# A change to a kernel

A Trainium2 kernel in raw Bass. Each change is traced through the code before it is run; then its result is given, and at the end why.

## The inputs

From the reference program:

~~~python
kernel_name = 'mk_seq_preln_d2_jaxref_r4_3c6320'
~~~

The reference program's inputs, by name, type and shape:

~~~text
L0_attn_x: float32 [16, 512, 256]
L0_attn_Wq: float32 [256, 256]
L0_attn_bq: float32 [256]
L0_attn_Wk: float32 [256, 256]
L0_attn_Wv: float32 [256, 256]
L0_attn_bv: float32 [256]
L0_attn_Wo: float32 [256, 256]
L0_attn_bo: float32 [256]
L0_ffn_w1_w: float32 [1024, 256]
L0_ffn_w1_s: float32 [1024]
L0_ffn_w2_w: float32 [1024, 256]
L0_ffn_w2_s: float32 [1024]
L0_ffn_h1_w: float32 [1024, 1024]
L0_ffn_h1_s: float32 [1024]
L0_ffn_h2_w: float32 [1024, 1024]
L0_ffn_h2_s: float32 [1024]
L0_ffn_w3_w: float32 [256, 1024]
L0_ffn_w3_s: float32 [256]
L1_attn_w_q: float32 [256, 256]
L1_attn_b_q: float32 [256]
L1_attn_w_k: float32 [256, 256]
L1_attn_b_k: float32 [256]
L1_attn_w_v: float32 [256, 256]
L1_attn_b_v: float32 [256]
L1_attn_w_out: float32 [256, 256]
L1_attn_b_out: float32 [256]
L1_ffn_weight: float32 [256, 256]
L1_ffn_aux_weight1: float32 [256, 256]
L1_ffn_aux_weight2: float32 [256, 256]
L1_ffn_bias: float32 [256]
~~~

## The kernel

This version passes the check below. Parts that the changes do not touch are left out, as marked.

~~~python
from collections import namedtuple
from contextlib import ExitStack
import numpy as np
import concourse.bass as bass
from concourse import mybir
F32 = mybir.dt.float32
F32R = mybir.dt.float32r
U16 = mybir.dt.uint16
I32 = mybir.dt.int32
ALU = mybir.AluOpType
ACT = mybir.ActivationFunctionType
AX = mybir.AxisListType
P = 128
D = 256
KD = D // P
HID = 1024
KH = HID // P
S = 512
NB = S // P
T = 16
HEAD = 16
HT = S // 2
HB = HT // P
PAIRS = KH // 2
SLOTS = 4
WHOLES = 2
RING = 4
EPS = 1e-5
LOOK = 2048
SQUARED = 768
SQ = 32
STATS = {"ln_stats": 3, "ln_pow": 1}
ADDS = {
# ... lines 34 to 48 left out
    "DNO": {"xn_ready": NB},
    "T": {"turned": 1, "xt_hi_ready": 2, "xt_lo_ready": 2},
    "AKV": {"att_fill": 1, "k_silu": 1, "phik_ready": 1},
    "AQ": {"att_fill": 2, "phiq_hi": 2, "phiq_ready": 2},
# ... lines 53 to 71 left out
RING_OF = {"": "att_fill", "a": "att_fill", "n": "att_fill", "c": "att_fill", "d": "ffn_fill"}
NOT_SEMAPHORES = {"ffn_fill", "att_fill", "a_tile"}
LATE = "ln_stats ln_pow xn_ready key_bias bias_added turned xt_hi_ready xt_lo_ready v_hi_ready z_hi_ready row_max exp_bias prob_hi_ready inverse tanh_done out_ready".split()
def own_name(name, who):
    return "late_" + name if who == "d" and name in LATE else name
def added(step):
    kind, number, who = step
    adds = ADDS[f"{kind}{number}" if kind in ("FOLD", "TAKE") else kind]
    return {RING_OF[who] if name == "att_fill" else own_name(name, who): n for name, n in adds.items()}
def steps_from(plan):
    steps = []
    for word in plan.split():
        who, _, name = word.rpartition(":")
        kind = name.rstrip("0123456789")
        digits = name[len(kind):]
        steps.append((kind, int(digits) if digits else 0, who))
    return steps
PLAN = steps_from("""
# ... lines 90 to 93 left out
def only(*whose):
    return [s for s in PLAN if s[2] in whose]
CHECKED = ["w12", "h1", "h2", "w3"]
def total(steps):
    out = {}
    for s in steps:
        for name, n in added(s).items():
            out[name] = out.get(name, 0) + n
    return out
LOOKS = [2 * KD * HID // LOOK, KH * HID // LOOK, KH * HID // LOOK, KH * D // LOOK]
Own = namedtuple("Own", "ring own xn turned xt qz kv_b values prob_t cq sm")
class Counts:
    def __init__(self, start, rate=None, it=None):
        self.now, self.rate, self.it = dict(start), rate or {}, it
        self.seen = {}
    def value(self, name, k=0):
        v = self.now.get(name, 0) + k
        r = self.rate.get(name, 0)
        return v if self.it is None or not r else self.it * r + v
    def bank(self, ring, k):
        v = self.now.get(ring, 0) + k
        n, r = v // RING + 1, self.rate.get(ring, 0) // RING
        return v % RING, (n if self.it is None or not r else self.it * r + n)
    def ago(self, ring, kind, j, late=False):
        return self.seen[kind, j, late].get(ring, 0) - self.now.get(ring, 0)
    def ahead(self, step):
        self.seen[step[0], step[1], step[2] == "d"] = dict(self.now)
        for name, n in added(step).items():
            self.now[name] = self.now.get(name, 0) + n
STAGE_OF = {"AST": "A", "BST": "B", "CST": "C", "DST": "C"}
def stage_of(step):
    return "E" if step[2] == "d" else STAGE_OF[step[0]]
def before(value):
    return None if isinstance(value, int) and value <= 1 else value - 1
PROLOGUE = steps_from("""
    a:AST a:ANO a:AB PREP a:T a:AKV0 SCALE a:AKV1 a:AKV2 a:AKV3 a:AS a:AQ a:AM LOOK00 a:AO
    n:BST0 LOOK01 n:BNO0 n:BT0 CHECK0""")
FIRST = steps_from("""
# ... lines 132 to 134 left out
BODY = PLAN
LAST = steps_from("""
    U0 U1 U2 U3 G0 G1 G2 G3 H0 H1 BST1 BNO1 H2 H3 BT1 W0 U0 U1 U2 U3 G0 G1 G2 G3 H0 H1 c:CST c:CNO H2 c:T H3 c:CB W1""")
TAIL = steps_from("""
# ... lines 139 to 141 left out
def build(nc, a):
    with ExitStack() as ctx:
        def sb(name, shape, dt=F32):
            return ctx.enter_context(nc.sbuf_tensor(name, shape, dt))
        def sem(name):
            return ctx.enter_context(nc.semaphore(name))
        banks = {r: [ctx.enter_context(nc.psum_tensor(f"{r}_{b}", [P, 512], F32)) for b in range(RING)]
# ... lines 149 to 156 left out
        def hi_lo(name, shape):
            return [sb(f"{name}_{part}", shape, F32R) for part in ("hi", "lo")]
# ... lines 159 to 185 left out
        xn = sb("xn", [P, NB, D])
        silu_q = xn[:].rearrange("p (k b) d -> p k (b d)", k=KD)
        xt = hi_lo("xt", [P, KD, S])
        qz_hi = sb("qz_hi", [P, KD, S], F32R)
        turned_at = -(-nc.sbuf_base // 32) * 32
        qz = [qz_hi, sb("qz_lo", [P, KD, S], F32R)]
        turned = nc.alloc_sbuf_tensor_at("turned", [P, KD, S], F32, offset=turned_at)
        kv_b = sb("kv_b", [P, NB, D])
        m_parts = sb("m_parts", [P, 2, KD, D], F32R)
# ... lines 195 to 213 left out
        raw_q, raw_k, raw_v, raw_out = (x[:, 2 + n // 2, 2 * (n % 2):2 * (n % 2) + 2, :] for n in range(4))
        raw_f, raw_a1, raw_a2, t1 = (staged[:, n] for n in range(4))
        bk_wide, bv_wide = (raw_a1[:, n].rearrange("p (k n) -> p k n", k=KD) for n in range(KD))
        late_squares = kv_b[:].rearrange("p a d -> p (a d)")
        def late(name, shape, at, dt=F32R):
            return nc.alloc_sbuf_tensor_at(f"late_{name}", shape, dt, offset=late_at + 4 * at)
        late_xn = late("xn", [P, NB, D], 0, F32)
        late_kv_b = late("kv_b", [P, NB, D], NB * D, F32)
        late_xt, late_qz, late_values = ([late(f"{name}_{part}", shape, (2 + 2 * n + k) * NB * D)
                                          for k, part in enumerate(("hi", "lo"))]
                                         for n, (name, shape) in enumerate((("xt", [P, KD, S]), ("qz", [P, KD, S]),
                                                                            ("values", [P, NB, D]))))
        late_turned = late("turned", [P, KD, S], 5 * NB * D, F32)
        late_prob_t = [late(f"prob_t_{part}", [P, NB, P], 8 * NB * D + n * NB * P) for n, part in enumerate(("hi", "lo"))]
        early = Own("att_fill", "", xn, turned, xt, qz, kv_b, values, prob_t, cq, sm)
        own_of = {"a": early, "c": early, "": early, "n": early,
                  "d": Own("ffn_fill", "late_", late_xn, late_turned, late_xt, late_qz, late_kv_b, late_values, late_prob_t, late_cq, late_sm)}
        full = {r: [sem(f"{r}_full{b}") for b in range(RING)] for r in banks}
        taken = {r: [sem(f"{r}_taken{b}") for b in range(RING)] for r in banks}
        names = sorted({n for increments in ADDS.values() for n in increments} - NOT_SEMAPHORES) + ["late_" + n for n in LATE]
        s = {n: sem(n) for n in names}
        x_loaded, x_stored = [sem(f"x_loaded{n}") for n in range(SLOTS)], sem("x_stored")
        a_loaded, c_loaded, small_loaded = sem("a_loaded"), sem("c_loaded"), sem("small_loaded")
        w_bounced = [sem(f"{n}_bounced") for n in CHECKED]
        w_loaded = [[sem(f"{n}_loaded{half}") for half in range(2)] for n in CHECKED]
        consts, wide, all_checked = sem("consts"), sem("wide"), sem("all_checked")
        start = {}
        phases = []
        for steps in (PROLOGUE, FIRST):
            phases.append(dict(start))
            for n, k in total(steps).items():
                start[n] = start.get(n, 0) + k
        phases.append(dict(start))
        rate = total(BODY)
        for n, k in rate.items():
            start[n] = start.get(n, 0) + k * (T - 2)
        phases.append(dict(start))
        for n, k in total(LAST).items():
            start[n] = start.get(n, 0) + k
        phases.append(dict(start))
        def steps_of(part, steps, counts, slots):
            for step in steps:
                part(step, counts, slots)
                counts.ahead(step)
        def walk_first(part):
            beginning = Counts(phases[0])
            steps_of(part, PROLOGUE, beginning, {"a": 0, "n": 0})
            steps_of(part, FIRST, beginning, {"": 0, "a": 1, "n": 1})
        def walk_rest(part):
            straight = Counts(phases[2])
            for it in range(T - 2):
                straight.seen = {}
                steps_of(part, BODY, straight, {"c": it % SLOTS, "": (it + 1) % SLOTS,
                                                "a": (it + 2) % SLOTS, "n": (it + 2) % SLOTS})
            straight.seen = {}
            steps_of(part, LAST, straight, {"c": (T - 2) % SLOTS, "": (T - 1) % SLOTS})
            steps_of(part, TAIL, straight, {"c": (T - 2) % SLOTS, "d": (T - 1) % SLOTS})
        def walk_rest_looped(eng, part):
            with nc.Fori(0, T - 2, engines=[eng.engine], hint_back_edge=True) as it:
                steps_of(part, BODY, Counts(phases[2], rate, it),
                         {"c": eng.snap(it % SLOTS), "": eng.snap((it + 1) % SLOTS),
                          "a": eng.snap((it + 2) % SLOTS), "n": eng.snap((it + 2) % SLOTS)})
            last = Counts(phases[3])
            steps_of(part, LAST, last, {"c": (T - 2) % SLOTS, "": (T - 1) % SLOTS})
            steps_of(part, TAIL, last, {"c": (T - 2) % SLOTS, "d": (T - 1) % SLOTS})
        def walk(part):
            walk_first(part)
            walk_rest(part)
        def wait(eng, which, value):
            if value is not None and not (isinstance(value, int) and value <= 0):
                eng.wait_ge(which, value)
        def wait_apart(eng, which, value):
            if isinstance(value, int):
                eng.wait_ge(which, value)
            else:
                register = eng.to_reg(value)
                eng.wait_ge(consts, 7)
                eng.wait_ge(which, register)
        def to_fill(eng, c, ring, k):
            b, n = c.bank(ring, k)
            wait(eng, taken[ring][b], before(n))
            return banks[ring][b], full[ring][b]
        def filled(eng, c, ring, k):
            b, n = c.bank(ring, k)
            eng.wait_ge(full[ring][b], n)
            return banks[ring][b], taken[ring][b]
        def wait_taken(eng, c, ring, k):
            b, n = c.bank(ring, k)
            eng.wait_ge(taken[ring][b], n)
        two = lambda bank: bank[:].rearrange("p (a n) -> p a n", a=2)
        four = lambda bank: bank[:].rearrange("p (a n) -> p a n", a=4)
        def landed(j):
            return w_loaded[j // 10][j % 10 * 2 // LOOKS[j // 10]]
        def low_halves(j):
            halves = checked[j // 10].bitcast(U16).rearrange("p (n h) -> p n h", h=2)[:, :, 0]
            piece = halves[:, j % 10 * LOOK:(j % 10 + 1) * LOOK]
            return piece[:, :SQUARED], piece[:, SQUARED:]
        row2 = lambda row: row[:, None, :].broadcast_to([P, 2, D])
        block = ctx.enter_context(nc.Block())
        x_in = a["L0_attn_x"].rearrange("t (b p) d -> t p b d", p=P)
        x_out = a["out"].rearrange("t (b p) d -> t p b d", p=P)
        def km(name):
            return a[name].rearrange("(k p) n -> p k n", p=P)
        @block.sync
        def _(sp):
            sp.dma_start(x[:, 0], x_in[0]).then_inc(x_loaded[0], 16)
            sp.dma_start(raw_wkv[:, :, 0:D], km("wk0T")).then_inc(a_loaded, 16)
            sp.dma_start(raw_wkv[:, :, D:2 * D], km("wv0T")).then_inc(a_loaded, 16)
            sp.dma_start(raw_wq, km("wq0T")).then_inc(a_loaded, 16)
            sp.dma_start(wo[:], km("wo0T")).then_inc(a_loaded, 16)
            sp.dma_start(rows[:, 0:5, :], a["rows"][None].broadcast_to([P, 5, D])).then_inc(small_loaded, 16)
            sp.dma_start(cols[:], a["cols"]).then_inc(small_loaded, 16)
            sp.dma_start(scales[:], a["scales"]).then_inc(small_loaded, 16)
            def bounce(layer, *names):
                for name in names:
                    sp.dma_start(a["scratch_" + name], a[name]).then_inc(w_bounced[layer], 16)
            def land(layer, half, name, tile):
                k = tile.shape[1]
                sp.dma_start(tile.bitcast(F32), a["scratch_" + name].rearrange("(k p) n -> p k n", p=P)[:, :k]
                             if half == 0 else
                             a["scratch_" + name].rearrange("(k p) n -> p k n", p=P)[:, -k:])\
                  .then_inc(w_loaded[layer][half], 16)
            bounce(0, "w1T", "w2T")
            sp.dma_start(x[:, 1], x_in[1]).then_inc(x_loaded[1], 16)
            for tile, name in ((raw_f, "wfT"), (raw_a1, "L1_ffn_aux_weight1"), (raw_q, "L1_attn_w_q"),
                               (raw_k, "L1_attn_w_k"), (raw_v, "L1_attn_w_v"), (raw_out, "woutT"),
                               (raw_a2, "L1_ffn_aux_weight2")):
                sp.dma_start(tile, km(name)).then_inc(c_loaded, 16)
            sp.wait_ge(w_bounced[0], 16 * 2)
            land(0, 0, "w1T", w12[:, 0])
            land(0, 1, "w2T", w12[:, 1])
            bounce(1, "h1T")
            bounce(3, "w3T")
            sp.wait_ge(w_bounced[1], 16)
            land(1, 0, "h1T", h1[:, :KH // 2])
            land(1, 1, "h1T", h1[:, KH // 2:])
            bounce(2, "h2T")
            sp.wait_ge(w_bounced[3], 16)
            land(3, 0, "w3T", w3[:])
            sp.wait_ge(w_bounced[2], 16)
            land(2, 0, "h2T", h2[:, :KH // 2])
            land(2, 1, "h2T", h2[:, KH // 2:])
            c = Counts(phases[0])
            for step in PROLOGUE + FIRST:
                if step[:2] == ("FOLD", 1):
                    wait_taken(sp, c, "att_fill", 0)
                    wait_taken(sp, c, "att_fill", 1)
                c.ahead(step)
            for t in range(2, SLOTS):
                sp.dma_start(x[:, t], x_in[t]).then_inc(x_loaded[t], 16)
            for t in range(T - SLOTS):
                sp.wait_ge(s["out_ready"], t + 1)
                sp.dma_start(x_out[t], x[:, t % SLOTS]).then_inc(x_stored, 16)
                sp.wait_ge(x_stored, 16 * t + 16)
                sp.dma_start(x[:, t % SLOTS], x_in[t + SLOTS]).then_inc(x_loaded[t % SLOTS], 16)
            for t in range(T - SLOTS, T):
                if t == T - 1:
                    sp.wait_ge(s["late_out_ready"], 1)
                else:
                    sp.wait_ge(s["out_ready"], t + 1)
                sp.dma_start(x_out[t], x[:, t % SLOTS]).then_inc(x_stored, 16)
            sp.wait_ge(x_stored, 16 * T)
        @block.gpsimd
        def _(pool):
            pool.memset(ident[:], 0.0).then_inc(consts, 1)
            pool.memset(head_mask[:], 1.0).then_inc(consts, 1)
            pool.memset(ones[:], 1.0).then_inc(consts, 1)
            pool.memset(minus_half[:], -0.5).then_inc(consts, 1)
            pool.wait_ge(consts, 4)
            pool.affine_select(out=ident[:], in_=ident[:], compare_op=ALU.not_equal, fill=1.0, base=0,
                               pattern=[[-1, P]], channel_multiplier=1).then_inc(consts, 1)
            hm = head_mask[:].rearrange("p (g r) -> p g r", r=HEAD)
            pool.affine_select(out=hm, in_=hm, compare_op=ALU.is_ge, fill=0.0, base=0,
                               pattern=[[-HEAD, P // HEAD], [0, HEAD]], channel_multiplier=1).then_inc(consts, 1)
            pool.wait_ge(consts, 6)
            pool.affine_select(out=hm, in_=hm, compare_op=ALU.is_ge, fill=0.0, base=HEAD - 1,
                               pattern=[[HEAD, P // HEAD], [0, HEAD]], channel_multiplier=-1).then_inc(consts, 1)
            def add_bias(c, own, xs, bias_row):
                pool.wait_ge(small_loaded, 16 * 3)
                wait_apart(pool, s[own.own + "xn_ready"], c.value(own.own + "xn_ready"))
                for b in range(0, NB, 2):
                    last = pool.tensor_tensor(xs[:, b:b + 2, :], xs[:, b:b + 2, :], row2(bias_row), ALU.add)
                last.then_inc(s[own.own + "bias_added"], 1)
            def inverse_deviation(c, own, stage, nb):
                wait_apart(pool, s[own.own + "ln_stats"], c.value(own.own + "ln_stats", 3))
                pool.tensor_tensor(rstd_of[stage][:, :nb], var_eps_of[stage][:, :nb], minus_half[:, :nb], ALU.pow)\
                    .then_inc(s[own.own + "ln_pow"], 1)
            def part(step, c, slots):
                kind, j, who = step
                own = own_of[who]
                if kind in STAGE_OF:
                    inverse_deviation(c, own, stage_of(step), HB if kind == "BST" else NB)
                elif kind in ("AB", "CB"):
                    add_bias(c, own, x[:, slots[who]], bo_row if kind == "AB" else bout_row)
                elif kind == "U":
                    n = c.now.get("ffn_ready", 0)
                    pool.wait_ge(s["hi_ready"], c.value("hi_ready", 1))
                    blocks = slice(2 * j, 2 * j + 2)
                    pool.tensor_tensor(act_lo[0][:, blocks], whole[:, n % WHOLES], act_hi[0][:, blocks].bitcast(F32),
                                       ALU.subtract).then_inc(s["ffn_ready"], 1)
                elif kind == "CF":
                    for g in range(2):
                        wait_apart(pool, s[own.own + "tanh_done"], c.value(own.own + "tanh_done", g + 1))
                        xs = x[:, slots[who], 2 * g:2 * g + 2, :]
                        last = pool.tensor_tensor(xs, xs, own.kv_b[:, 2 * g:2 * g + 2, :], ALU.add)
                    last.then_inc(s[own.own + "out_ready"], 1)
            walk(part)
        @block.vector
        def _(dve):
            def statistics(c, own, xs, stage, nb):
                mv = mv_of[stage]
                for b in range(nb):
                    last = dve.bn_stats(st[:, b, :], xs[:, b, :])
                last.then_inc(s[own.own + "ln_stats"], 1)
                wait_apart(dve, s[own.own + "ln_stats"], c.value(own.own + "ln_stats", 1))
                for b in range(nb):
                    last = dve.bn_aggr(mv[:, b, :], st[:, b, :])
                last.then_inc(s[own.own + "ln_stats"], 1)
                dve.wait_ge(s[own.own + "ln_stats"], c.value(own.own + "ln_stats", 2))
                dve.tensor_scalar(var_eps_of[stage][:, :nb], mv[:, :nb, 1], EPS, None, ALU.add)\
                   .then_inc(s[own.own + "ln_stats"], 1)
            def normalise(c, own, xs, out, stage, nb):
                dve.wait_ge(s[own.own + "ln_pow"], c.value(own.own + "ln_pow"))
                for b in range(nb):
                    dve.tensor_scalar(out[:, b, :], xs[:, b, :], mv_of[stage][:, b, 0:1],
                                      rstd_of[stage][:, b:b + 1], ALU.subtract, ALU.mult).then_inc(s[own.own + "xn_ready"], 1)
            def part(step, c, slots):
                kind, j, who = step
                own = own_of[who]
                if kind == "AST":
                    n = c.value("a_tile")
                    dve.wait_ge(x_loaded[n % SLOTS], 16 * (n // SLOTS + 1))
                    statistics(c, own, x[:, slots[who]], "A", NB)
                elif kind == "CST":
                    wait_apart(dve, s["b_done"], c.value("b_done"))
                    statistics(c, own, x[:, slots[who]], stage_of(step), NB)
                elif kind in ("ANO", "CNO", "DNO"):
                    normalise(c, own, x[:, slots[who]], own.xn, "A" if kind == "ANO" else "E" if who == "d" else "C", NB)
                elif kind == "CQ":
                    dve.wait_ge(s[own.own + "xn_ready"], c.value(own.own + "xn_ready"))
                    for b in range(NB):
                        last = dve.tensor_tensor_reduce(own.kv_b[:, b, :], own.xn[:, b, :], u_row, 1.0, 0.0,
                                                        ALU.mult, ALU.add, own.cq[:, 0, b:b + 1])
                    last.then_inc(s[own.own + "key_bias"], 1)
                    dve.wait_ge(s[own.own + "key_bias"], c.value(own.own + "key_bias", 1))
                    dve.tensor_scalar(own.cq[:, 1, :], own.cq[:, 0, :], z_bias[:, KD:KD + 1], None, ALU.add)\
                       .then_inc(s[own.own + "key_bias"], 1)
                elif kind == "DST":
                    b, n = c.bank(own.ring, c.ago(own.ring, "CO", NB - 1, who == "d"))
                    wait_apart(dve, taken[own.ring][b], n)
                    statistics(c, own, x[:, slots[who]], stage_of(step), NB)
                elif kind == "BST":
                    xs = x[:, slots[who]]
                    if j == 0:
                        b, n = c.bank("att_fill", c.ago("att_fill", "AO", 0) + 1)
                        wait_apart(dve, taken["att_fill"][b], n)
                    statistics(c, own, xs[:, HB * j:HB * j + HB], "B", HB)
                elif kind == "BNO":
                    normalise(c, own, x[:, slots[who], HB * j:HB * j + HB], xn_b, "B", HB)
                elif kind == "T":
                    norm = "ANO" if who == "a" else "DNO" if ("DNO", 0, who == "d") in c.seen else "CNO"
                    dve.wait_ge(s[own.own + "xn_ready"],
                                c.value(own.own + "xn_ready", c.ago(own.own + "xn_ready", norm, 0, who == "d") + NB))
                    for there in range(0, P, SQ):
                        for here in range(0, P, SQ):
                            into = own.turned[there:there + SQ].rearrange("p k (b n) -> p b k n", b=NB)
                            last = dve.transpose(into[:, :, :, here:here + SQ],
                                                 own.xn[here:here + SQ].rearrange("p b (k n) -> p b k n", k=KD)
                                                 [:, :, :, there:there + SQ])
                    last.then_inc(s[own.own + "turned"], 1)
                    for k in range(KD):
                        dve.wait_ge(s[own.own + "xt_hi_ready"], c.value(own.own + "xt_hi_ready", k + 1))
                        dve.tensor_tensor(own.xt[1][:, k, :], own.turned[:, k, :], own.xt[0][:, k, :].bitcast(F32),
                                          ALU.subtract).then_inc(s[own.own + "xt_lo_ready"], 1)
                elif kind == "BT":
                    bank, out = filled(dve, c, "ffn_fill", 0)
                    dve.wait_ge(s["bt_hi"], c.value("bt_hi", 1))
                    dve.tensor_tensor(half_lo[:], two(bank), half_hi[:].bitcast(F32), ALU.subtract).then_inc(out, 1)
                elif kind == "U":
                    n = c.now.get("ffn_ready", 0)
                    wait_taken(dve, c, "ffn_fill", 0)
                    bank, out = filled(dve, c, "ffn_fill", 1)
                    wait(dve, s["ffn_ready"], c.value("ffn_ready", 1 - WHOLES))
                    for o in range(2):
                        last = dve.scalar_tensor_tensor(whole[:, n % WHOLES, o, :], two(bank)[:, o, :],
                                                        scales[:, 1, 2 * j + o:2 * j + o + 1],
                                                        gated[:, j % 2, o, :], ALU.mult, ALU.mult)
                    last.then_inc(out, 1)
                    wait_taken(dve, c, "ffn_fill", 1)
                    dve.tensor_copy(act_hi[0][:, 2 * j:2 * j + 2], whole[:, n % WHOLES]).then_inc(s["hi_ready"], 1)
                elif kind in ("G", "H"):
                    n, dst, blocks = c.now.get("ffn_ready", 0), 1 if kind == "G" else 0, slice(2 * j, 2 * j + 2)
                    wait_taken(dve, c, "ffn_fill", 0)
                    dve.tensor_copy(act_hi[dst][:, blocks], whole[:, n % WHOLES]).then_inc(s["hi_ready"], 1)
                    dve.wait_ge(s["hi_ready"], c.value("hi_ready", 1))
                    dve.tensor_tensor(act_lo[dst][:, blocks], whole[:, n % WHOLES], act_hi[dst][:, blocks].bitcast(F32),
                                      ALU.subtract).then_inc(s["ffn_ready"], 1)
                elif kind == "W":
                    bank, out = filled(dve, c, "ffn_fill", 0)
                    dve.tensor_tensor(w_tmp[:], two(bank), row2(s3_row), ALU.mult).then_inc(out, 1)
                    wait_taken(dve, c, "ffn_fill", 0)
                    xs = x[:, slots[who], HB * j:HB * j + HB, :]
                    dve.tensor_tensor(xs, xs, w_tmp[:], ALU.add).then_inc(s["b_done"], 1)
                elif kind == "AKV":
                    if j == 0 and c.it is None:
                        dve.wait_ge(small_loaded, 16 * 3)
                    if j == 0:
                        wait(dve, s[own.own + "out_ready"], c.value(own.own + "out_ready"))
                    dve.wait_ge(s["k_silu"], c.value("k_silu", 1))
                    bank, out = filled(dve, c, "att_fill", 0)
                    dve.tensor_tensor(kv_b[:, j, :], bank[:, D:2 * D], bv_row, ALU.add).then_inc(out, 1)
                    dve.tensor_scalar(xn[:, j, :], xn[:, j, :], 1.0, None, ALU.add).then_inc(s["phik_ready"], 1)
                elif kind == "AQ":
                    for k in range(KD):
                        wait_taken(dve, c, "att_fill", k)
                        dve.tensor_scalar(qz[0][:, k, :], silu_q[:, k, :], 1.0, None, ALU.add)\
                           .then_inc(s["phiq_hi"], 1)
                        dve.wait_ge(s["phiq_hi"], c.value("phiq_hi", k + 1))
                        dve.scalar_tensor_tensor(qz[1][:, k, :], silu_q[:, k, :], 1.0, qz[0][:, k, :].bitcast(F32),
                                                 ALU.add, ALU.subtract).then_inc(s["phiq_ready"], 1)
                elif kind == "SCALE":
                    dve.tensor_scalar(scaled_bq[:], cols[:, 0, :], HEAD ** -0.25, None, ALU.mult).then_inc(wide, 1)
                elif kind == "AS":
                    if c.it is None:
                        dve.wait_ge(consts, 7)
                    bank, out = filled(dve, c, "att_fill", 0)
                    dve.tensor_tensor(kv[:], four(bank)[:, 0:2, :], head_mask[:, None, :].broadcast_to([P, 2, P]),
                                      ALU.mult).then_inc(out, 1)
                elif kind == "AM":
                    bank, out = filled(dve, c, "att_fill", 0)
                    dve.wait_ge(s["m_hi_ready"], c.value("m_hi_ready", 1))
                    dve.tensor_tensor(m_sb[1], two(bank), m_sb[0].bitcast(F32), ALU.subtract).then_inc(out, 1)
                elif kind == "CZ":
                    for k in range(KD):
                        bank, out = filled(dve, c, own.ring, k)
                        dve.wait_ge(s[own.own + "z_hi_ready"], c.value(own.own + "z_hi_ready", k + 1))
                        dve.scalar_tensor_tensor(own.qz[1][:, k, :], bank[:], z_bias[:, k:k + 1],
                                                 own.qz[0][:, k, :].bitcast(F32), ALU.add, ALU.subtract).then_inc(out, 1)
                elif kind == "AO":
                    dve.wait_ge(s[own.own + "bias_added"], c.value(own.own + "bias_added"))
                    for g in range(2):
                        bank, out = filled(dve, c, "att_fill", g)
                        xs = x[:, slots[who], 2 * g:2 * g + 2, :]
                        dve.tensor_tensor(xs, two(bank), xs, ALU.add).then_inc(out, 1)
                elif kind == "CV":
                    for g in range(2):
                        bank, out = filled(dve, c, own.ring, g)
                        dve.wait_ge(s[own.own + "v_hi_ready"], c.value(own.own + "v_hi_ready", g + 1))
                        blocks = slice(2 * g, 2 * g + 2)
                        dve.tensor_tensor(own.values[1][:, blocks, :], two(bank), own.values[0][:, blocks, :].bitcast(F32),
                                          ALU.subtract).then_inc(out, 1)
                elif kind == "CP":
                    bank, out = filled(dve, c, own.ring, 0)
                    dve.wait_ge(s[own.own + "prob_hi_ready"], c.value(own.own + "prob_hi_ready", 1))
                    dve.tensor_tensor(own.prob_t[1][:], four(bank), own.prob_t[0][:].bitcast(F32), ALU.subtract)\
                       .then_inc(out, 1)
                elif kind == "CS":
                    bank, _ = filled(dve, c, own.ring, 0)
                    q = slice(j, j + 1)
                    dve.tensor_reduce(own.sm[:, 0, q], bank[:], AX.X, ALU.max).then_inc(s[own.own + "row_max"], 1)
                    dve.wait_ge(s[own.own + "row_max"], c.value(own.own + "row_max", 1))
                    dve.scalar_tensor_tensor(own.sm[:, 1, q], own.sm[:, 0, q], own.cq[:, 1, q], own.cq[:, 1, q],
                                             ALU.add, ALU.subtract).then_inc(s[own.own + "row_max"], 1)
                    dve.wait_ge(s[own.own + "row_max"], c.value(own.own + "row_max", 2))
                    dve.tensor_scalar(own.sm[:, 2, q], own.sm[:, 1, q], -float(D) ** -0.5, None, ALU.mult)\
                       .then_inc(s[own.own + "exp_bias"], 1)
                elif kind == "CO":
                    q = slice(j, j + 1)
                    bank, out = filled(dve, c, own.ring, 0)
                    dve.reciprocal(own.sm[:, 4, q], own.sm[:, 3, q]).then_inc(s[own.own + "inverse"], 1)
                    dve.wait_ge(s[own.own + "inverse"], c.value(own.own + "inverse", 1))
                    dve.wait_ge(s[own.own + "bias_added"], c.value(own.own + "bias_added"))
                    xs = x[:, slots[who], j, :]
                    dve.scalar_tensor_tensor(xs, bank[:, 0:D], own.sm[:, 4, q], xs, ALU.mult, ALU.add).then_inc(out, 1)
                elif kind == "CF":
                    for g in range(2):
                        bank, out = filled(dve, c, own.ring, g)
                        dve.tensor_tensor(own.kv_b[:, 2 * g:2 * g + 2, :], two(bank), row2(fb_row), ALU.add).then_inc(out, 1)
                elif kind == "PREP":
                    for n, (whole_w, parts_w) in enumerate(((raw_wkv, wkv), (raw_wq, wq))):
                        dve.wait_ge(s["split_hi"], n + 1)
                        dve.tensor_tensor(parts_w[1][:], whole_w, parts_w[0][:].bitcast(F32), ALU.subtract)\
                           .then_inc(s["split_lo"], 1)
                elif kind == "WIDE":
                    for k in range(KD):
                        dve.tensor_scalar(bk_wide[:, k, :], ones[:], cols[:, 2, k:k + 1], None, ALU.mult)\
                           .then_inc(wide, 1)
                        dve.tensor_scalar(bv_wide[:, k, :], ones[:], cols[:, 3, k:k + 1], None, ALU.mult)\
                           .then_inc(wide, 1)
                elif kind == "TAKE":
                    first = c.ago("att_fill", "FOLD", j)
                    def take_split(k, dst, nth):
                        bank, out = filled(dve, c, "att_fill", first + k)
                        dve.tensor_copy(dst[0][:], two(bank)).then_inc(s["fold_hi"], 1)
                        dve.wait_ge(s["fold_hi"], nth)
                        dve.tensor_tensor(dst[1][:], two(bank), dst[0][:].bitcast(F32), ALU.subtract).then_inc(out, 1)
                    if j == 0:
                        bank, out = filled(dve, c, "att_fill", first)
                        dve.tensor_copy(t1, two(bank)).then_inc(out, 1)
                        take_split(1, wz, 1)
                        take_split(2, wvo, 2)
                    else:
                        bank, out = filled(dve, c, "att_fill", first)
                        dve.tensor_copy(z_bias[:], bank[:, 0:KD + 1]).then_inc(out, 1)
                        bank, out = filled(dve, c, "att_fill", first + 1)
                        dve.tensor_copy(u_row, two(bank)[:, 1, :])
                        dve.tensor_tensor(bout_row, two(bank)[:, 0, :], bout_row, ALU.add).then_inc(out, 1)
                        take_split(2, wf, 3)
                elif kind == "LOOK":
                    dve.wait_ge(landed(j), 16)
                    dve.tensor_reduce(lowsum[:, j // 10, 2 * (j % 10):2 * (j % 10) + 1], low_halves(j)[1],
                                      AX.X, ALU.max).then_inc(s["look_max"], 1)
                elif kind == "CHECK":
                    bank, out = filled(dve, c, "att_fill", 0)
                    dve.tensor_reduce(flag[:, j:j + 1], bank[:, 0:2 * LOOKS[j]], AX.X, ALU.add).then_inc(out, 1)
                    if j == len(CHECKED) - 1:
                        wait_taken(dve, c, "att_fill", 0)
                        dve.tensor_reduce(flag[:, 4:5], flag[:, 0:4], AX.X, ALU.add).then_inc(all_checked, 1)
            walk(part)
        @block.scalar
        def _(act):
            def part(step, c, slots):
                kind, j, who = step
                own = own_of[who]
                if kind == "T":
                    act.wait_ge(s[own.own + "turned"], c.value(own.own + "turned", 1))
                    for k in range(KD):
                        act.activation(own.xt[0][:, k, :], own.turned[:, k, :], ACT.Copy)\
                           .then_inc(s[own.own + "xt_hi_ready"], 1)
                elif kind == "BT":
                    bank, _ = filled(act, c, "ffn_fill", 0)
                    act.activation(half_hi[:], two(bank), ACT.Copy).then_inc(s["bt_hi"], 1)
                elif kind == "U":
                    if j >= 2:
                        wait_taken(act, c, "ffn_fill", -3)
                    bank, out = filled(act, c, "ffn_fill", 0)
                    for o in range(2):
                        last = act.activation(gated[:, j % 2, o, :], two(bank)[:, o, :], ACT.Silu,
                                              scale=scales[:, 0, 2 * j + o:2 * j + o + 1])
                    last.then_inc(out, 1)
                elif kind in ("G", "H"):
                    n = c.now.get("ffn_ready", 0)
                    act.wait_ge(s["ffn_ready"], c.value("ffn_ready", 1 - WHOLES))
                    bank, out = filled(act, c, "ffn_fill", 0)
                    layer = 2 if kind == "G" else 3
                    for o in range(2):
                        last = act.activation(whole[:, n % WHOLES, o, :], two(bank)[:, o, :], ACT.Gelu,
                                              scale=scales[:, layer, 2 * j + o:2 * j + o + 1])
                    last.then_inc(out, 1)
                elif kind == "AKV":
                    bank, _ = filled(act, c, "att_fill", 0)
                    act.activation(xn[:, j, :], bank[:, 0:D], ACT.Silu, scale=HEAD ** -0.25)\
                       .then_inc(s["k_silu"], 1)
                elif kind == "AQ":
                    act.wait_ge(wide, 1)
                    for k in range(KD):
                        bank, out = filled(act, c, "att_fill", k)
                        act.activation(silu_q[:, k, :], bank[:], ACT.Silu, bias=scaled_bq[:, k:k + 1],
                                       scale=HEAD ** -0.25).then_inc(out, 1)
                elif kind == "CV":
                    for g in range(2):
                        bank, _ = filled(act, c, own.ring, g)
                        act.activation(own.values[0][:, 2 * g:2 * g + 2, :], two(bank), ACT.Copy)\
                           .then_inc(s[own.own + "v_hi_ready"], 1)
                elif kind == "AM":
                    bank, _ = filled(act, c, "att_fill", 0)
                    act.activation(m_sb[0], two(bank), ACT.Copy).then_inc(s["m_hi_ready"], 1)
                elif kind == "CZ":
                    for k in range(KD):
                        bank, _ = filled(act, c, own.ring, k)
                        act.activation(own.qz[0][:, k, :], bank[:], ACT.Identity, bias=z_bias[:, k:k + 1])\
                           .then_inc(s[own.own + "z_hi_ready"], 1)
                elif kind == "CS":
                    bank, out = filled(act, c, own.ring, 0)
# ... lines 688 to 699 left out
                elif kind == "LOOK":
                    act.wait_ge(landed(j), 16)
                    wait(act, s["look_sum"], c.value("look_sum"))
                    act.activation(early_squares[:] if j < 20 else late_squares[:, :SQUARED], low_halves(j)[0], ACT.Square,
                                   accum_out=lowsum[:, j // 10, 2 * (j % 10) + 1:2 * (j % 10) + 2])\
# ... lines 705 to 711 left out
        def _(pe):
            flags = {}
            plain = {"form": None}
            def product(out, pairs):
                for n, (lhsT, rhs) in enumerate(pairs):
                    last = pe.matmul(out, lhsT, rhs, start=n == 0, stop=n == len(pairs) - 1)
                return last
            def pairs3(lhsT, rhs):
                return [(lhsT[0], rhs[0]), (lhsT[0], rhs[1]), (lhsT[1], rhs[0])]
            def product3(out, blocks):
                return product(out, [pair for lhsT, rhs in blocks for pair in pairs3(lhsT, rhs)])
            def of(parts, *index):
                return [part[(slice(None), *index)] for part in parts]
            def ffn_products(c, layer, emit):
                if plain["form"] is not None:
                    emit(plain["form"])
                    return
                if layer not in flags:
                    wait_taken(pe, c, "att_fill", c.ago("att_fill", "CHECK", layer))
                    flags[layer] = pe.value_load(flag[0:1, layer:layer + 1].bitcast(I32))
                with pe.If(flags[layer] != 0):
                    emit(lambda ap: ap.bitcast(F32))
                with pe.Else():
                    emit(lambda ap: ap)
            def hidden(c, layer, weights, src, j):
                bank, done = to_fill(pe, c, "ffn_fill", 0)
                def emit(view):
                    for k in range(KH):
                        if j == 0 and k % 2 == 0:
                            pe.wait_ge(s["ffn_ready"], c.value("ffn_ready", k // 2 + 1 - PAIRS))
                        for o in range(2):
                            w = weights[:, k, (2 * j + o) * P:(2 * j + o + 1) * P]
                            for half, moving in enumerate((act_hi[src], act_lo[src])):
                                last = pe.matmul(two(bank)[:, o, :], view(w), view(moving[:, k, :]),
                                                 start=k == 0 and o == 0 and half == 0,
                                                 stop=k == KH - 1 and half == 1, skip_group_check=True)
                    last.then_inc(done, 1)
                ffn_products(c, layer, emit)
            def part(step, c, slots):
# ... lines 751 to 765 left out
                    def emit(view):
                        for which, (bank, done) in enumerate(((a_bank, a_done), (b_bank, b_done))):
                            for o in range(2):
                                cols_o = slice((2 * j + o) * P, (2 * j + o + 1) * P)
                                last = product(two(bank)[:, o, :],
                                               [(view(w12[:, which, k, cols_o]), view(moving[:, k, :]))
                                                for k in range(KD) for moving in (half_hi, half_lo)])
                            last.then_inc(done, 1)
# ... lines 774 to 780 left out
                    def emit(view):
                        for k in range(KH):
                            if k % 2 == 0:
                                pe.wait_ge(s["ffn_ready"], c.value("ffn_ready", k // 2 + 1 - PAIRS))
                            for b in range(HB):
                                for half, part_of in enumerate((act_hi[0], act_lo[0])):
                                    last = pe.matmul(two(bank)[:, b, :], view(part_of[:, k, b * P:(b + 1) * P]),
                                                     view(w3[:, k, :]), start=k == 0 and b == 0 and half == 0,
                                                     stop=k == KH - 1 and half == 1, skip_group_check=True)
                        last.then_inc(done, 1)
                    ffn_products(c, 3, emit)
                elif kind == "AKV":
                    if j == 0:
                        pe.wait_ge(s["xt_lo_ready"], c.value("xt_lo_ready"))
                        if c.it is None:
                            pe.wait_ge(s["split_lo"], 1)
                    bank, done = to_fill(pe, c, "att_fill", 0)
                    tok = slice(j * P, (j + 1) * P)
                    product3(bank[:], [(of(xt, k, tok), of(wkv, k, slice(None))) for k in range(KD)])\
                        .then_inc(done, 1)
                elif kind == "AQ":
                    if c.it is None:
                        pe.wait_ge(s["split_lo"], 2)
                    for o in range(KD):
                        bank, done = to_fill(pe, c, "att_fill", o)
                        out_o = slice(o * P, (o + 1) * P)
                        product3(bank[:], [(of(wq, k, out_o), of(xt, k, slice(None))) for k in range(KD)])\
                            .then_inc(done, 1)
                elif kind == "AS":
# ... lines 810 to 832 left out
                elif kind == "CV":
                    pe.wait_ge(s[own.own + "xt_lo_ready"], c.value(own.own + "xt_lo_ready"))
                    for g in range(2):
                        bank, done = to_fill(pe, c, own.ring, g)
                        for b in range(2):
                            tok = slice((2 * g + b) * P, (2 * g + b + 1) * P)
                            last = product3(two(bank)[:, b, :],
                                            [(of(own.xt, k, tok), of(wvo, k, slice(None))) for k in range(KD)])
                        last.then_inc(done, 1)
                elif kind == "CZ":
                    for o in range(KD):
                        bank, done = to_fill(pe, c, own.ring, o)
                        out_o = slice(o * P, (o + 1) * P)
                        product3(bank[:], [(of(wz, k, out_o), of(own.xt, k, slice(None))) for k in range(KD)])\
                            .then_inc(done, 1)
                elif kind == "CS":
# ... lines 849 to 852 left out
                    tok = slice(j * P, (j + 1) * P)
                    product3(bank[:], [(of(own.qz, k, tok), of(own.xt, k, slice(None))) for k in range(KD)])\
                        .then_inc(done, 1)
                elif kind == "CP":
# ... lines 857 to 870 left out
                elif kind == "CF":
                    pe.wait_ge(s[own.own + "xt_lo_ready"], c.value(own.own + "xt_lo_ready"))
                    for g in range(2):
                        bank, done = to_fill(pe, c, own.ring, g)
                        for b in range(2):
                            tok = slice((2 * g + b) * P, (2 * g + b + 1) * P)
                            last = product3(two(bank)[:, b, :],
                                            [(of(own.xt, k, tok), of(wf, k, slice(None))) for k in range(KD)])
                        last.then_inc(done, 1)
                elif kind == "FOLD" and j == 0:
# ... lines 881 to 919 left out
def kernel(**inputs):
    import concourse.bacc as bacc
    from concourse.bass_utils import run_bass_kernel_spmd
    def t(name):
        return np.ascontiguousarray(np.asarray(inputs[name]).T)
    def columns(*names):
        return np.ascontiguousarray(np.stack([np.asarray(inputs[name]).reshape(-1, P).T for name in names], axis=1))
# ... lines 927 to 940 left out
    for name, array in given.items():
        arrays["in_" + name] = array
        args[name] = nc.dram_tensor("in_" + name, array.shape, F32, kind="ExternalInput").ap()
    for name in ("w1T", "w2T", "h1T", "h2T", "w3T"):
        args["scratch_" + name] = nc.dram_tensor("scratch_" + name, given[name].shape, F32, kind="Internal").ap()
    args["out"] = nc.dram_tensor("out_0", (T, S, D), F32, kind="ExternalOutput").ap()
# ... lines 947 to 950 left out
~~~

## The check

Each version is built for the chip and then run in the instruction-level simulator with its race detector on. The run must end, and the outputs must be finite and agree with the reference within bounds. A version can fail by a data race, a semaphore race, a deadlock, NaN or inf, wrong values, a read of memory that it has not written, or a refusal by the build. The simulator fills memory that was never written with NaN and refuses most reads of bytes that still belong to an earlier tile.

## Change 1, to the kernel above

~~~diff
--- before.py
+++ after.py
@@ -411,6 +411,11 @@
                     blocks = slice(2 * j, 2 * j + 2)
                     pool.tensor_tensor(act_lo[0][:, blocks], whole[:, n % WHOLES], act_hi[0][:, blocks].bitcast(F32),
                                        ALU.subtract).then_inc(s["ffn_ready"], 1)
+                elif kind == "T":
+                    for k in range(KD):
+                        wait_apart(pool, s[own.own + "xt_hi_ready"], c.value(own.own + "xt_hi_ready", k + 1))
+                        pool.tensor_tensor(own.xt[1][:, k, :], own.turned[:, k, :], own.xt[0][:, k, :].bitcast(F32),
+                                           ALU.subtract).then_inc(s[own.own + "xt_lo_ready"], 1)
                 elif kind == "CF":
                     for g in range(2):
                         wait_apart(pool, s[own.own + "tanh_done"], c.value(own.own + "tanh_done", g + 1))
@@ -474,6 +479,7 @@
                     norm = "ANO" if who == "a" else "DNO" if ("DNO", 0, who == "d") in c.seen else "CNO"
                     dve.wait_ge(s[own.own + "xn_ready"],
                                 c.value(own.own + "xn_ready", c.ago(own.own + "xn_ready", norm, 0, who == "d") + NB))
+                    wait(dve, s[own.own + "xt_lo_ready"], c.value(own.own + "xt_lo_ready"))
                     for there in range(0, P, SQ):
                         for here in range(0, P, SQ):
                             into = own.turned[there:there + SQ].rearrange("p k (b n) -> p b k n", b=NB)
@@ -481,10 +487,6 @@
                                                  own.xn[here:here + SQ].rearrange("p b (k n) -> p b k n", k=KD)
                                                  [:, :, :, there:there + SQ])
                     last.then_inc(s[own.own + "turned"], 1)
-                    for k in range(KD):
-                        dve.wait_ge(s[own.own + "xt_hi_ready"], c.value(own.own + "xt_hi_ready", k + 1))
-                        dve.tensor_tensor(own.xt[1][:, k, :], own.turned[:, k, :], own.xt[0][:, k, :].bitcast(F32),
-                                          ALU.subtract).then_inc(s[own.own + "xt_lo_ready"], 1)
                 elif kind == "BT":
                     bank, out = filled(dve, c, "ffn_fill", 0)
                     dve.wait_ge(s["bt_hi"], c.value("bt_hi", 1))
~~~

### Trace

1. Hunks in order.
   - Pool `part` gains kind `T`: for k = 0, 1 it waits `xt_hi_ready`, reads `own.turned[:, k, :]` and `own.xt[0]`, writes `own.xt[1]`, and adds 1 to `xt_lo_ready`.
   - Vector `T` gains `wait(dve, xt_lo_ready, c.value(...))` before the transposes.
   - Vector `T` loses its two `xt_hi_ready` waits and two subtractions.

2. Is the operation legal on Pool? All three operands are SBUF and [128, 512]. The inputs are F32 and F32 by bitcast, the output is F32R from `hi_lo`. `U` on Pool already subtracts with an F32 bitcast. The Trainium skill's PSUM page bars GpSimd from PSUM, and no operand is there. This closes.

3. Counts. `"T": {"turned": 1, "xt_hi_ready": 2, "xt_lo_ready": 2}` stays true: Pool adds two, Vector none.
   - First `a:T` in PROLOGUE: now = 0; Pool waits hi at 1, then 2; lo ends at 2.
   - A second early `T`: Vector waits lo ≥ 2, Pool waits hi at 3 and 4, lo ends at 4.
   - A middle one after m early steps: Vector waits lo ≥ 2m, Pool hi at 2m+1 and 2m+2.
   - The `d` step uses `late_xt_lo_ready`, value 0, and `wait` drops it; no earlier late `T` exists.
   - Pool runs `walk(part)`, which is unrolled, so values are ints and `wait_apart` is a plain wait.

4. Does Pool see finished `turned` bytes? `last.then_inc(turned)` follows the sixteen transposes on Vector. ACT waits `turned`, copies slice k and increments hi; Pool waits hi. The chain transposes → ACT → Pool covers both the `turned` read and the `xt[0]` read. The fourfold read across partitions written by other engines is behind semaphores, so the Pool core-to-core warning does not apply.

5. `turned` is placed at `turned_at`, the address `qz_lo` takes next. Can a Vector write to `qz[1]` land while Pool still reads `turned`? For `a`: `AQ` on Vector does `wait_taken` on a bank ACT took after PE filled it. PE passed `pe.wait_ge(s["xt_lo_ready"], c.value("xt_lo_ready"))` in `AKV` 0 earlier on its queue. So Pool's completion precedes PE's `AQ` matmul, then ACT, then the write. This closes without Vector's old program order.

6. The same for `CZ`: Vector waits `full` from PE, whose `CZ` reads `own.xt[1]`. `CV` and `CF` wait lo; `CZ` prints no wait. The `C` order is in left-out plan lines and the wait of `CS` may be in left-out lines. PE needed some wait before reading `xt[1]` already when Vector wrote it; an ordering through a `taken` bank alone cannot be excluded from the printed lines. With `CV` ahead of `CZ` it closes exactly as step 5. The late copy has `late_turned` at 5·NB·D, the same offset as late `qz_lo` (2+2+1 = 5), so the same chain serves it.

7. Next `T`: do new transposes overwrite `turned` under Pool's old read? `wait(dve, xt_lo_ready, ...)` with all earlier counts closes it. It also implies ACT's earlier reads ended, since Pool waited both hi counts.

8. Does Pool overwrite `xt[1]` while PE reads the previous tile? The old write followed Vector's waits on PE-filled banks. Pool now follows hi, which follows `turned`, which follows those same Vector waits. ACT's write of `xt[0]` rests on the same chain. Closed.

9. What else used the removed Vector wait on ACT? `AKV` writes of `xn` and `kv_b` wait `k_silu` and `full`. ACT's write of `xn` follows PE, which follows lo, Pool, ACT and the transposes that read `xn`. `CQ` touches `cq` and `kv_b`; the earlier `kv_b` users have waits of their own such as `out_ready`. No printed access loses its order.

10. Semaphore race? `xt_lo_ready` is raised by Pool alone. The next rise needs new transposes, which wait for the previous count; ACT's next hi rise comes after the same wait. No two engines share one of the counts `turned`, `xt_hi_ready` and `xt_lo_ready`.

11. Deadlock? Pool's neighbours follow the common plan order: in `PROLOGUE` `AB` before `a:T`, and in `LAST` `H2 c:T H3 c:CB`. Pool at `T` needs Vector and ACT at `T` only; Vector's new wait needs an earlier Pool step. `CB` behind `T` delays `bias_added`, but neither half of `T` waits for it. Every edge goes back in the plan or within the step, so no cycle forms.

12. Weighing: no fault found. The riskiest access is Pool's read of `turned` under the `qz_lo` alias, closed by PE's lo wait in `AKV` for `a`, and for `c`/`d` by the one in `CV` if it leads. The next reuse is closed by the added Vector wait. The forecast is a pass, with residual doubt from the hidden plan.

Verdict before the run: it passes the check (chance of passing: 88 in 100).

### Result

The version failed with a data race.

~~~text
RaceCondition: Single-core race (core 0)
WRITE(xn) without proper synchronization with prior op READ(xn) which is DVE instruction #334, but this WRITE is only synchronized with DVE instructions through #332.
Prior Instruction I-1562 : DVE StreamTranspose wait:S[xt_lo_ready]>=6 out=[dt.float32@turned_50_set:[[1024, 32], [128, 4], [512, 2], [1, 32]]] in=[dt.float32@xn_set:[[1024, 32], [128, 8], [1, 32]]] 
Current Instruction I-1579 : DVE TensorScalarPtr wait:S[ln_pow]>=9 out=[dt.float32@xn_set:[[1024, 128], [1, 256]]] in=[dt.float32@x_set+2048:[[4096, 128], [1, 256]], dt.float32@mv_A_set:[[8, 128], [1, 1]], dt.float32@rstd_A_set:[[4, 128], [1, 1]]] op0=AluOpType.subtract reverse0=False op1=AluOpType.mult reverse1=False apply_transpose=False is_tensor_scalar_addr=False is_scalar_tensor_tensor=False is_tensor_tensor_scan=False negate_second_output=False  update:S[xn_ready]++1
~~~

## Trying a fix

The message names two instructions on Vector. The earlier, #334, is a `StreamTranspose` of step `T` that reads `xn` after `xt_lo_ready>=6`. The later is a `TensorScalarPtr` of `ANO` in `normalise`, with `mv_A` and `x_set+2048`, slot 2; it waits `ln_pow>=9` and overwrites `xn`. The message finds this write synchronized with Vector only through #332. Queue order alone does not prove that the transposes have finished reading. The removed `dve.wait_ge(... "xt_hi_ready" ...)` proved it by transposes, `turned`, ACT, hi, Vector. Step 9 checked `AKV` but missed `ANO`; the added lo wait stands before the new transposes and covers only older ones. `CNO` and `DNO` share the exposure. A wait in `T` on both hi increments serves every following writer, late copies included, and restores Vector's former knowledge of ACT; a wait in `normalise` would restore less.

~~~diff
--- before.py
+++ after.py
@@ -488,4 +488,5 @@
                                                  [:, :, :, there:there + SQ])
                     last.then_inc(s[own.own + "turned"], 1)
+                    dve.wait_ge(s[own.own + "xt_hi_ready"], c.value(own.own + "xt_hi_ready", KD))
                 elif kind == "BT":
                     bank, out = filled(dve, c, "ffn_fill", 0)
~~~

ACT raises `xt_hi_ready` twice only after `turned`, so the restored wait puts all sixteen reads of `xn` before any later Vector write. `KD` is 2, matching `ADDS`, and `own.own` selects the late semaphore. ACT needs nothing from Vector after `turned`, so no cycle forms, and the subtractions stay on Pool. The remaining risk is an alias or a PE wait in left-out lines that meets Pool's read of `turned`; it weighs little. Chance of passing: 90 in 100.

The patched version passed the check.

The run confirms that the check accepts the version with Vector's wait back in `T`; it was not run on a chip. The patch cures the fault but over-orders: for the reported read a wait for `turned` alone would be enough, so Vector also waits for ACT's two copies without need. Such a wait could also stand before `normalise` in the `ANO`/`CNO`/`DNO` branch. A wait for `turned` alone in `T` was not run. "`CNO` and `DNO` share the exposure" is a guess: the printed `LAST` places one `CNO`, but the `T` before it, and every `DNO`, stand in left-out plan lines, and waits on PE-filled banks in between may already order them.

## Why change 1 failed

The rule is that an overwrite on the same engine, here Vector, needs a wait or an explicit drain showing that the earlier read has finished. That the overwrite needs synchronization with the earlier read comes from the message. Before the change, Vector's own wait inside `T` gave that, as a by-product of its subtractions. For the chip, the Trainium skill's VectorE page measures stale same-engine read-after-write and says unheld operations may start early. The pair here is an overwrite after a read, and no run shown tells whether a chip would be harmed by it.

The trace in hindsight. Step 9 went wrong. It asked the right question, but listed ACT's write of `xn`, `kv_b` and `CQ`, then concluded "No printed access loses its order." It left out `normalise(c, own, x[:, slots[who]], own.xn, ...)`, Vector's own write of the buffer that the transposes read.

The printed code was enough to raise the question, though the plan lines that place this `ANO` after a `T` are left out: `own_of` gives `a` and `c` the same `xn`, `normalise` waits only for `ln_pow`, and that count follows `statistics`, which does not read `xn`. Nothing in those waits depends on `turned`, unless the `T` stands before the `AST` in the plan: then Pool's `pow` would follow Pool's own `xt_hi_ready` waits, and `ln_pow` would cover the transposes. That the message finds Vector covered only through #332 shows that it was not so here.

Step 6 left the `c` and `d` alias on the condition "With `CV` ahead", which it had not established. Step 8 said `xt[1]` follows "those same Vector waits" without naming them for each reader. Neither gap is what the message reports, and the patched version passed without touching either. Step 3's early counts hold: a wait of 6 means three earlier early-owner `T` steps. Its claim that no earlier late `T` exists is not shown: `T` picks `DNO` or `CNO` for the late owner too, which suggests two late `T` steps, and `TAIL` is left out. A second one would wait for 2, which `c.value` computes. Steps 4 and 7 correctly order Pool's reads, but neither tells Vector, before the next `normalise`, that the transposes finished.

To carry over. When work and its waits move from Vector to another engine, list every later Vector write to buffers that the preceding Vector instructions read, and find a remaining wait that shows those reads finished. The checker here did not accept Vector's queue order for that.
